# A change to a kernel

A Trainium2 kernel in raw Bass. Each change is traced through the code before it is run; then its result is given, and at the end why.

## The inputs

The reference program's inputs, by name, type and shape:

~~~text
L0_attn_a_x: float32 [2, 1024, 128]
L0_attn_a_Wq: float32 [128, 128]
L0_attn_a_Wk: float32 [128, 128]
L0_attn_a_Wv: float32 [128, 128]
L0_attn_a_Wo: float32 [128, 128]
L0_attn_b_fwd_a_logit: float32 [128]
L0_attn_b_fwd_Wx: float32 [128, 128]
L0_attn_b_fwd_bx: float32 [128]
L0_attn_b_fwd_Wgx: float32 [128, 128]
L0_attn_b_fwd_bgx: float32 [128]
L0_attn_b_fwd_Wga: float32 [128, 128]
L0_attn_b_fwd_bga: float32 [128]
L0_attn_b_fwd_Wo: float32 [128, 128]
L0_attn_b_fwd_bo: float32 [128]
L0_attn_b_bwd_a_logit: float32 [128]
L0_attn_b_bwd_Wx: float32 [128, 128]
L0_attn_b_bwd_bx: float32 [128]
L0_attn_b_bwd_Wgx: float32 [128, 128]
L0_attn_b_bwd_bgx: float32 [128]
L0_attn_b_bwd_Wga: float32 [128, 128]
L0_attn_b_bwd_bga: float32 [128]
L0_attn_b_bwd_Wo: float32 [128, 128]
L0_attn_b_bwd_bo: float32 [128]
L0_attn_b_ld_W: float32 [128, 128]
L0_attn_b_ld_b: float32 [128]
L0_ffn_weight: float32 [128, 128]
L0_ffn_alpha: float32 [1]
L0_ffn_bias: float32 [128]
L1_attn_a_Wq: float32 [128, 128]
L1_attn_a_Wk: float32 [128, 128]
L1_attn_a_Wv: float32 [128, 128]
L1_attn_a_Wo: float32 [128, 128]
L1_attn_a_bo: float32 [128]
L1_attn_b_W_query: float32 [16, 128, 8]
L1_attn_b_W_key: float32 [16, 128, 8]
L1_attn_b_W_val: float32 [16, 128, 8]
L1_attn_b_W_out: float32 [16, 8, 128]
L1_ffn_Wg: float32 [128, 8]
L1_ffn_We: float32 [128, 128]
L1_ffn_be: float32 [128]
~~~

## The kernel

This version passes the check below. Parts that the changes do not touch are left out, as marked.

~~~python
from contextlib import ExitStack
import numpy as np
import concourse.bass as bass
from concourse import mybir
ALU = mybir.AluOpType
ACT = mybir.ActivationFunctionType
AX = mybir.AxisListType
F32 = mybir.dt.float32
BF16 = mybir.dt.bfloat16
F16 = mybir.dt.float16
P = 128
B, S = 2, 1024
N = B * S
NC = N // 512
NT = N // P
# ... lines 16 to 25 left out
E = 8
# ... lines 27 to 43 left out
B_NAMES = ["f_a", "f_bx", "f_bgx", "f_bga", "f_bo", "b_a", "b_bx", "b_bgx", "b_bga", "b_bo", "ld_b",
           "ffn_b", "bo", "be", "alpha"]
WI = {n: i for i, n in enumerate(W_NAMES)}
BI = {n: i for i, n in enumerate(B_NAMES)}
def build(nc, xT, weights, biases, wg, out, stages=8):
    with ExitStack() as ctx:
        def sb(name, shape, dt=F32):
            return ctx.enter_context(nc.sbuf_tensor(name, shape, dt))
        def sem(name):
            return ctx.enter_context(nc.semaphore(name))
# ... lines 54 to 61 left out
        bank = [ctx.enter_context(nc.psum_tensor(f"bank{i}", [P, 512], F32)) for i in range(2)]
        wide = ctx.enter_context(nc.psum_tensor("wide", [P, 6, 512], F32))
        def bk(i):
            return wide[:, i, :] if i < 6 else bank[i - 6][:, :]
        x = sb("x", [P, N])
        xcsq = sb("xcsq", [P, 2 * N])
        xc, sq = xcsq[:, 0:N], xcsq[:, N:2 * N]
        xp = sb("xp", [P, B, PADW])
        W = sb("W", [P, len(W_NAMES), P])
        bias = sb("bias", [P, len(B_NAMES)])
        wgs = sb("wgs", [P, E])
        ident = sb("ident", [P, P])
        identb = sb("identb", [P, P], BF16)
        ones = sb("ones", [P, P])
        meanw = sb("meanw", [P, P])
        tri = sb("tri", [P, P])
        epsc = sb("epsc", [P, 1])
        keep = sb("keep", [P, E, NT])
        rank = sb("rank", [P, NT, E])
        maskq = sb("maskq", [P, WT, P], BF16)
# ... lines 82 to 88 stand in the diff
        eas = sb("eas", [P, 4])
        big = sb("big", [P, 7 * N])
        V = sb("V", [P, B * WT, H, D + 1])
        aT = sq
# ... lines 93 to 103 left out
        partf = big[:, 4 * N:4 * N + 3072].bitcast(BF16).rearrange("p (n i c) -> p n i c", n=2, i=3)
        of = big[:, 6 * N:6 * N + 512].rearrange("p (n c) -> p n c", n=4)
        denf = big[0:4 * H, 6 * N + 512:6 * N + 1024].rearrange("p (n c) -> p n c", n=4)
# ... lines 107 to 112 stand in the diff
        nmf = sb("nmf", [P, 4, 4])
        nms = sb("nms", [P, 4, 32], BF16)
        nmt = sb("nmt", [P, 4, 32], BF16)
# ... lines 116 to 132 left out
        rb = big[:, 3 * N:7 * N].rearrange("p (n t) -> p n t", n=2)
        rc = xcsq
        mgb = big[:, 4 * N:5 * N]
        me = sb("me", [P, NT, E])
        mw = sb("mw", [P, NT, E])
        moh = sb("moh", [P, NT * E])
        mloc = sb("mloc", [P, NT, E])
        mt1 = sb("mt1", [P, E, NT])
        mt2 = sb("mt2", [P, E, NT])
        mst = sb("mst", [P, 6, NT])
        mgate = sb("mgate", [P, NT])
# ... lines 144 to 146 left out
        q0_const = sem("q0_const")
        tw = sem("tw")
        tw_sum = sem("tw_sum")
# ... lines 150 to 157 stand in the diff
        part2, part3, part_v = sem("part2"), sem("part3"), sem("part_v")
        partw_out = [sem(f"partw_out{i}") for i in range(2)]
        q0_max = sem("q0_max")
# ... lines 161 to 181 left out
        g0v = sem("g0v")
        g0a = sem("g0a")
        at_out, o_mm = sem("at_out"), sem("o_mm")
# ... lines 185 to 197 stand in the diff
        def xnt(t):
            b, o = t // KT, HALF + P * (t % KT)
            return xp[:, b, o:o + P]
# ... lines 201 to 221 left out
            b, h = u // H, u % H
            return b, h // 2, 64 * (h % 2), h
        def place(i):
# ... lines 225 to 231 stand in the diff
        R_GELU2 = R_OUT + NC
# ... lines 233 to 238 stand in the diff
            for c in range(NC):
                sp.dma_start(xch(x, c), xT[:, 512 * c:512 * c + 512]).then_inc(x_loaded, 16)
                sp.wait_ge(x_loaded, 16 * (c + 1))
            sp.dma_start(W[:, :, :], weights).then_inc(w_loaded, 16)
            sp.dma_start(bias[:, :], biases).then_inc(w_loaded, 16)
            sp.dma_start(wgs[:, :], wg).then_inc(w_loaded, 16)
# ... lines 245 to 252 left out
            def windowed_attention():
                def store(b, k):
                    sp.wait_ge(part3, 2 * len(WG) * b + len(WG) * (2 - k))
                    for j, i in enumerate(ROW_PARTS[k]):
# ... lines 257 to 280 left out
                def batch_in(b):
# ... lines 282 to 284 left out
                    sp.dma_start(aT[:, S * b:S * b + S], ow_dram[b, :, 0:D, 0:S]).then_inc(w_in, 16)
# ... lines 286 to 328 left out
            def full_attention(layer):
# ... lines 330 to 360 left out
                def block_in(blk, c):
                    at = 512 * blk + P * c
                    sp.dma_start(aT[:, at:at + P], o_dram[blk, :, c, 0:D, :]).then_inc(o_in[blk], 16)
# ... lines 364 to 386 left out
            for stage in range(nst):
                if stage in (0, 4, 6):
                    layer = {0: 0, 4: 1, 6: 2}[stage]
# ... lines 390 to 393 left out
            for c in range(NC):
                sp.wait_ge(x_new, NC * (nst - 1) + c + 1)
                sp.dma_start(out[:, 512 * c:512 * c + 512], xch(x, c)).then_inc(stored, 16)
            sp.wait_ge(stored, 16 * NC)
        @block.gpsimd
        def _(pool):
            n = [0]
            def step(ins):
                n[0] += 1
                ins.then_inc(c_steps, 1)
                pool.wait_ge(c_steps, n[0])
            def select(v, op, fill, base, pattern, cm):
# ... lines 406 to 411 stand in the diff
            select(ident[:, :], ALU.not_equal, 1.0, 0, [[-1, P]], 1)
            step(pool.memset(xp[:, :, 0:HALF], 0.0))
            step(pool.memset(xp[:, :, HALF + S:PADW], 0.0))
            pool.drain().then_inc(ln_const, 1)
            pool.memset(onesb[:, :], 1.0).then_inc(ones_rows, 1)
            step(pool.memset(V[:, :, :, D:D + 1], 1.0))
            step(pool.memset(hmask[:, :], 1.0))
            select(hmask[:, :], ALU.is_ge, 0.0, 0, [[-D, H]], 1)
            select(hmask[:, :], ALU.is_ge, 0.0, D - 1, [[D, H]], -1)
            step(pool.memset(hmaskT[:, :, :], 1.0))
            select(hmaskT[:, :, :], ALU.is_equal, 0.0, 0, [[-1, H], [0, D + 1]], 1)
            step(pool.memset(s0[:, :, :, :], 0.0))
            pool.drain().then_inc(q0_const, 1)
            step(pool.memset(nms[:, :, :], 0.0))
            step(pool.memset(identb[:, :], 0.0))
            select(identb[:, :], ALU.not_equal, 1.0, 0, [[-1, P]], 1)
            step(pool.memset(maskq[:, :, :], 0.0))
# ... lines 429 to 432 left out
            step(pool.memset(maskk[:, :, :], 0.0))
# ... lines 434 to 439 left out
            step(pool.memset(tri[:, :], 1.0))
            select(tri[:, :], ALU.is_ge, 0.0, 0, [[1, P]], -1)
            step(pool.memset(keep[:, :, :], 1.0))
            step(pool.memset(keep[:, :, 0:1], 0.0))
            for e in range(E):
                step(pool.memset(rank[:, :, e:e + 1], float(E - e)))
            step(pool.memset(sel[:, :, :], 1.0))
            select(sel[:, :, :], ALU.is_ge, 0.0, 0, [[P, 4], [1, P]], -D)
            select(sel[:, :, :], ALU.is_ge, 0.0, D - 1, [[-P, 4], [-1, P]], D)
            step(pool.memset(selw[:, :, :], 0.0))
# ... lines 450 to 452 left out
            def split_shift(s, nm, rows):
                n = nm.shape[1]
                first, second = nms[0:rows, s % 4, 0:n], nms[0:rows, s % 4, n:2 * n]
                if s >= 4:
                    pool.wait_ge(nm_turned, s - 3)
# ... lines 458 to 505 stand in the diff
                pe.wait_ge(win_ready, 3)
                free = []
                m = 0
                for n, (kind, b, mov, cols, at) in enumerate(chunks()):
# ... lines 510 to 516 left out
                    if kind == "v":
                        for t in range(at, at + cols // P):
                            ins = mm(bk(n % CBUF)[:, (t - at) * P:(t - at + 1) * P], xwin[:, t // WT, t % WT, :], wn)
                        free.append(("v", n - m + 1))
                    else:
                        ins = mm(bk(n % CBUF)[:, 0:cols], wn, mov)
# ... lines 523 to 525 left out
            def project_full(layer):
                done = []
                for n, (kind, c, m) in enumerate(halves(layer)):
# ... lines 529 to 534 left out
                    pe.wait_ge(xn_ready, NC * (2 * layer + 2) + c + 1)
# ... lines 536 to 560 left out
            def zero_values():
                pe.wait_ge(g0v, 4)
                for b in range(B):
                    for t in range(WT):
                        ins = mm(bk(7)[0:H, 160 * b:160 * b + H * (D + 1)], s0t[:, b, t, :],
# ... lines 566 to 568 left out
            def zero_column():
                pe.wait_ge(g0v, 14)
                for b in range(B):
                    ins = mm(bk(7)[:, 400 + b:401 + b], z0[:, b, :, :].rearrange("p h d -> p (h d)"),
                             ones[0:H, 0:1])
                ins.then_inc(g0, 1)
            def keep_busy(count, o):
                cols = maskk[:, :, :].rearrange("p t k -> p (t k)")[:, 0:512]
                for _ in range(count):
                    mm(o, identb[:, :], cols)
            def windowed_attention():
                pe.wait_ge(part3, QK_W)
# ... lines 581 to 586 stand in the diff
                    n = len(WG) * u + g
                    t, k = WG[g]
                    if g == 0 and u % H % 4 < 2:
# ... lines 590 to 592 left out
                    mm(bk(g)[0:QT, 0:k * P], identb[0:QT, 0:QT],
                       maskq[0:QT, t:t + k, :].rearrange("p t k -> p (t k)"))
                def maximum(u, g, y):
# ... lines 596 to 598 left out
                    ins = mm(bk(g)[0:QT, (y - t) * P:(y - t + 1) * P], qopw[r:r + KR, p, q0:q0 + QT],
# ... lines 600 to 602 left out
                def mask_scores(u, g):
# ... lines 604 to 611 left out
                    mm(bk(3 + g)[:, 0:k * QT], identb[:, :], maskk[:, t:t + k, :].rearrange("p t k -> p (t k)"))
# ... lines 613 to 727 left out
            def project_out_window():
                pe.wait_ge(wx_read, len(WG) * UNITS)
                pe.wait_ge(moe_const, 1)
                for c in range(NC):
                    pe.wait_ge(w_rden, c // 2 + 1)
                    if c == 3:
                        pe.wait_ge(ws_exp, len(WG) * UNITS)
                    for j in range(4):
                        ins = mm(bk(c)[:, j * P:j * P + P], selw[:, 4 * (c % 2) + j, :], denw[:, c // 2, :])
# ... lines 737 to 744 stand in the diff
                pe.wait_ge(sc_exp, KT * SLOTS * layer)
                pe.wait_ge(pv_evac, UNITS + SLOTS * layer)
                pe.wait_ge(moe_const, 1)
                def spread(c):
                    pe.wait_ge(o_rden, NC * (layer - 1) + c + 1)
                    for j in range(4):
                        ins = mm(bk(c)[:, j * P:j * P + P], sel[:, j, :], rdenf[:, c, :])
# ... lines 752 to 768 stand in the diff
                for d in range(2):
                    p = "fb"[d]
                    for c in range(NC):
# ... lines 772 to 775 left out
                        mm(bk(c), w(p + "_x"), rg[:, 0, 512 * c:512 * c + 512]).then_inc(r_pe, 1)
                    for c in range(NC):
# ... lines 778 to 781 left out
                        mm(bk(4 + 2 * (n % 2)), w(p + "_gx"), u).then_inc(r_pe, 1)
                        mm(bk(5 + 2 * (n % 2)), w(p + "_ga"), u).then_inc(r_pe, 1)
                        n += 1
                pe.wait_ge(r_dve, R_SCAN)
                for c in range(NC):
                    mm(bk(c), w("f_o"), rg[:, 1, 512 * c:512 * c + 512], stop=False)
                    mm(bk(c), w("b_o"), rg[:, 2, 512 * c:512 * c + 512], start=False).then_inc(r_pe, 1)
# ... lines 789 to 811 stand in the diff
                    ternary()
# ... lines 813 to 842 stand in the diff
                    act.copy(xwin[:, b, :, P - 1:P],
                             xp[:, b, HALF:HALF + 1].unsqueeze(1).broadcast_to((P, WT, 1))).then_inc(win_ready, 1)
                def second(m, r, o):
                    act.wait_ge(residue, m + 1)
                    fn(o, r, ACT.Copy).then_inc(part2, 1)
                before = None
                m = 0
                for n, (kind, b, _, cols, at) in enumerate(chunks()):
                    src = bk(n % CBUF)[:, 0:cols]
                    act.wait_ge(proj_mm, n + 1)
                    if kind == "v":
                        fn(V[:, at:at + cols // P, :, 0:D], src.rearrange("p (t h d) -> p t h d", h=H, d=D),
                           ACT.Copy).then_inc(part_v, 1)
                    else:
                        if b and at == 0:
                            act.wait_ge(partw_out[int(kind == "q")], 96)
                        if kind == "k":
                            o = partk[:, :, at:at + cols]
                            fn(kf[:, b * KW + at:b * KW + at + cols], src, ACT.Copy)
                        else:
                            o = partq[:, :, at:at + cols]
                            if at == 0:
                                fn(q0f[:, b:b + 1], src[:, 0:1], ACT.Copy)
                        fn(o[:, 0, :], src, ACT.Copy).then_inc(part1, 1)
# ... lines 867 to 872 left out
            def project_full(layer):
                def second(k, c, m):
                    act.wait_ge(fp_res, m + 1)
                    fn(partf[:, k, 1, 512 * (c % 2):512 * (c % 2) + 512], res[:, m % 3, :],
                       ACT.Copy).then_inc(fp_second, 1)
                before = None
                for n, (kind, c, m) in enumerate(halves(layer), 3 * NC * (layer - 1)):
                    act.wait_ge(fp_mm, n + 1)
                    src = bk(4 + n % CBUF)
                    if kind == "v":
                        fn(V[:, 4 * c:4 * c + 4, :, 0:D], src.rearrange("p (t h d) -> p t h d", h=H, d=D),
                           ACT.Copy).then_inc(fp_v, 1)
                    else:
# ... lines 886 to 888 left out
                        fn(partf[:, k, 0, 512 * (c % 2):512 * (c % 2) + 512], src, ACT.Copy).then_inc(fp_first, 1)
# ... lines 890 to 906 left out
            def windowed_attention():
# ... lines 908 to 917 left out
                def values_out(u):
# ... lines 919 to 921 left out
                    fn(ow[:, u % 4, :], bk(6 + u % 2)[:, 0:OW], ACT.Copy).then_inc(pv_evac, 1)
# ... lines 923 to 928 left out
            def full_attention(layer):
                s0 = UNITS + (layer - 1) * SLOTS
                n0 = (layer - 1) * SLOTS
                def weights(i, t):
# ... lines 933 to 936 left out
                    fn(ptf[:, n % PTS, :], bk(4 + n % 3), ACT.Exp, scale=SCALE).then_inc(sc_exp, 1)
                def values_out(i):
# ... lines 939 to 942 left out
                    fn(of[:, s % 4, :], bk(7)[:, 0:P], ACT.Copy).then_inc(pv_evac, 1)
# ... lines 944 to 949 left out
            def recurrent():
                def r(ins):
                    ins.then_inc(r_act, 1)
                for c in range(NC):
                    act.wait_ge(xn_ready, NC * 2 + c + 1)
                    r(fn(rg[:, 0, 512 * c:512 * c + 512], xn(c), ACT.Gelu_apprx_tanh))
                fn(eas[:, 0:1], bcol("f_a"), ACT.Sigmoid).then_inc(ea_ready, 1)
                fn(eas[:, 1:2], bcol("b_a"), ACT.Sigmoid).then_inc(ea_ready, 1)
                for d in range(2):
                    p = "fb"[d]
                    for c in range(NC):
                        act.wait_ge(r_pe, 3 * NC * d + c + 1)
                        r(fn(rg[:, 1 + d, 512 * c:512 * c + 512], bk(c), ACT.Identity, bias=bcol(p + "_bx")))
                    for c in range(NC):
                        k = 2 * ((NC * d + c) % 2)
                        act.wait_ge(r_pe, 3 * NC * d + NC + 2 * c + 2)
                        r(fn(rb[:, 0, 512 * (NC * d + c):512 * (NC * d + c) + 512], bk(4 + k), ACT.Sigmoid, bias=bcol(p + "_bgx")))
                        r(fn(rb[:, 1, 512 * (NC * d + c):512 * (NC * d + c) + 512], bk(5 + k), ACT.Sigmoid, bias=bcol(p + "_bga")))
                for d in range(2):
                    for c in range(NC):
                        at = 512 * (NC * d + c)
                        act.wait_ge(r_dve, 2 * (NC * d + c) + 1)
                        r(fn(rc[:, at:at + 512], rb[:, 1, at:at + 512], ACT.Square))
                        act.wait_ge(r_act, R_SQ + 2 * (NC * d + c) + 1)
                        r(fn(rc[:, at:at + 512], rc[:, at:at + 512], ACT.Sqrt, scale=-1.0, bias=ones[:, 0:1]))
                for c in range(NC):
                    act.wait_ge(r_pe, 6 * NC + c + 1)
                    act.wait_ge(r_dve, R_HB)
                    r(fn(rg[:, 0, 512 * c:512 * c + 512], bk(c), ACT.Identity, scale=0.5, bias=eas[:, 3:4]))
                for c in range(NC):
                    act.wait_ge(r_dve, R_HB + c + 1)
                    r(fn(rb[:, 0, 512 * c:512 * c + 512], rg[:, 0, 512 * c:512 * c + 512], ACT.Gelu_apprx_tanh))
            def moe(k):
# ... lines 983 to 993 stand in the diff
                    windowed_attention()
                if stage == 2:
                    recurrent()
                if stage == 4 or stage == 6:
                    project_full(stage // 2 - 1)
                    full_attention(stage // 2 - 1)
                if stage == 5 or stage == 7:
                    moe(stage // 2 - 2)
        @block.vector
        def _(dve):
            def tt(o, a, b, op):
                return nc.vector.tensor_tensor(o, a, b, op)
            def spread(y, column):
                return tt(diag[:, y, :, :], ident[:, :].unsqueeze(1).broadcast_to((P, 4, P)),
# ... lines 1008 to 1029 stand in the diff
                dve.wait_ge(tw_sum, 1)
                nc.vector.tensor_scalar(ts_[:, 1:2], bk(6)[:, 0:1], 1.0 / (P * P), 0.7,
                                        ALU.mult, ALU.mult).then_inc(tw, 1)
                dve.wait_ge(tw, 2)
                nc.vector.tensor_scalar(ts_[:, 2:3], ts_[:, 1:2], -1.0, None, ALU.mult).then_inc(tw, 1)
                dve.wait_ge(tw, 3)
                nc.vector.tensor_scalar(tg[:, 0, :], w("tern"), ts_[:, 1:2], bcol("alpha"), ALU.is_gt, ALU.mult)
                nc.vector.tensor_scalar(tg[:, 1, :], w("tern"), ts_[:, 2:3], bcol("alpha"), ALU.is_lt,
                                        ALU.mult).then_inc(tw, 1)
                dve.wait_ge(tw, 4)
                tt(tern[:, :], tg[:, 0, :], tg[:, 1, :], ALU.subtract).then_inc(tw, 1)
            def project_window():
                for b in range(B):
                    dve.wait_ge(xn_ready, NC)
# ... lines 1044 to 1046 left out
                def third(m, r, o):
                    dve.wait_ge(part2, m + 1)
                    tt(o[:, 2, :], r, o[:, 1, :], ALU.subtract).then_inc(part3, 1)
                before = None
                m = 0
                for n, (kind, b, _, cols, at) in enumerate(chunks()):
                    if kind != "v":
                        o, r = (partk if kind == "k" else partq)[:, :, at:at + cols], res[:, m % CBUF, 0:cols]
# ... lines 1055 to 1057 left out
                        tt(r, bk(n % CBUF)[:, 0:cols], o[:, 0, :], ALU.subtract).then_inc(residue, 1)
# ... lines 1059 to 1064 left out
            def project_full(layer):
                def third(k, c, m):
                    dve.wait_ge(fp_second, m + 1)
                    o = partf[:, k, :, 512 * (c % 2):512 * (c % 2) + 512]
                    tt(o[:, 2, :], res[:, m % 3, :], o[:, 1, :], ALU.subtract).then_inc(fp_third, 1)
                before = None
                for n, (kind, c, m) in enumerate(halves(layer), 3 * NC * (layer - 1)):
                    if kind != "v":
# ... lines 1073 to 1076 left out
                        tt(res[:, m % 3, :], bk(4 + n % CBUF), partf[:, k, 0, 512 * (c % 2):512 * (c % 2) + 512],
                           ALU.subtract).then_inc(fp_res, 1)
# ... lines 1079 to 1087 left out
            def zero_maximum(b):
# ... lines 1089 to 1095 left out
                nc.vector.tensor_reduce(s0s[:, b, 0:1], q0x[:, b, :], AX.X, ALU.max).then_inc(q0_max, 1)
                dve.wait_ge(q0_max, 2 + 2 * b)
                nc.vector.tensor_scalar(s0s[:, b, 1:2], s0s[:, b, 0:1], -SCALE, None, ALU.mult).then_inc(g0v, 1)
# ... lines 1099 to 1102 left out
            def zero_divide():
                dve.wait_ge(g0, 4)
                k = 4
                for b in range(B):
                    tt(o0[:, b, :, :], bk(7)[0:H, 160 * b:160 * b + H * (D + 1)].rearrange("p (h d) -> p h d", h=H),
                       hmaskT[:, :, :], ALU.mult).then_inc(g0v, 1)
                    dve.wait_ge(g0v, k + 1)
                    nc.vector.tensor_reduce(o0s[:, b, :], o0[:, b, :, :].rearrange("p h d -> p d h"), AX.X,
                                            ALU.add).then_inc(g0v, 1)
                    dve.wait_ge(g0v, k + 2)
                    nc.vector.reciprocal(s0s[:, b, 2:3], o0s[:, b, D:D + 1]).then_inc(g0v, 1)
                    dve.wait_ge(g0v, k + 3)
                    nc.vector.tensor_scalar(o0s[:, b, 0:D], o0s[:, b, 0:D], s0s[:, b, 2:3], None,
                                            ALU.mult).then_inc(g0v, 1)
                    dve.wait_ge(g0v, k + 4)
                    tt(z0[:, b, :, :], hmaskT[:, :, 0:D], o0s[:, b, 0:D].unsqueeze(1).broadcast_to((H, H, D)),
                       ALU.mult).then_inc(g0v, 1)
# ... lines 1120 to 1128 left out
            def windowed_attention():
                def maximum(u, g):
                    t, k = WG[g]
                    dve.wait_ge(wx_ready, len(WG) * u + g + 1)
                    nc.vector.tensor_reduce(nmw[0:QT, u % 4, t:t + k],
                                            bk(g)[0:QT, 0:k * P].rearrange("p (t k) -> p t k", k=P),
                                            AX.X, ALU.max, negate=True).then_inc(wx_read, 1)
                def reciprocal(b):
                    dve.wait_ge(w_den, 16 * (b + 1))
                    nc.vector.reciprocal(denw[:, b, :], denw[:, b, :]).then_inc(w_rden, 1)
# ... lines 1139 to 1175 left out
            def reciprocal(layer, blk):
                dve.wait_ge(o_den, 16 * (NC * (layer - 1) + blk + 1))
                d = denf[:, blk, :]
                if layer == 1:
                    nc.vector.tensor_scalar(d, d, DEN_EPS, None, ALU.add).then_inc(o_eps, 1)
                    dve.wait_ge(o_eps, blk + 1)
                nc.vector.reciprocal(rdenf[:, blk, :], d).then_inc(o_rden, 1)
            def add_projection(layer, stage):
                for c in range(NC):
# ... lines 1185 to 1189 left out
                    tt(xch(aT, c), xch(aT, c), bk(c), ALU.mult).then_inc(at_out, 1)
# ... lines 1191 to 1194 left out
                for c in range(NC):
                    dve.wait_ge(o_mm, NC * layer + c + 1)
                    if layer == 1:
                        nc.vector.scalar_tensor_tensor(xch(x, c), bk(4 + c), bcol("bo"), xch(x, c), ALU.add,
                                                       ALU.add).then_inc(x_new, 1)
                    else:
                        tt(xch(x, c), bk(4 + c), xch(x, c), ALU.add).then_inc(x_new, 1)
            def ffn(k):
                for c in range(NC):
                    dve.wait_ge(f_mm, NC * k + c + 1)
                    nc.vector.scalar_tensor_tensor(xch(x, c), bk(4 + c), bcol("ffn_b"), xch(x, c), ALU.add,
                                                   ALU.add).then_inc(x_new, 1)
            def recurrent():
# ... lines 1208 to 1220 left out
                for d in range(2):
                    for c in range(NC):
# ... lines 1223 to 1226 left out
                        r(tt(g, g, rc[:, at:at + 512], ALU.mult))
                for d in range(2):
                    for b in range(B):
                        at = N * d + S * b
                        dve.wait_ge(r_dve, 2 * 2 * NC + 2 * NC)
                        a, g, h = rb[:, 1, at:at + S], rb[:, 0, at:at + S], rg[:, 1 + d, S * b:S * b + S]
                        if d:
                            a, g, h = a[:, ::-1], g[:, ::-1], h[:, ::-1]
                        r(nc.vector.tensor_tensor_scan(h, a, g, 0.0, ALU.mult, ALU.add))
                assert n[0] == R_SCAN, n[0]
                r(tt(eas[:, 2:3], bcol("f_bo"), bcol("b_bo"), ALU.add))
                dve.wait_ge(r_dve, n[0])
                r(nc.vector.tensor_scalar(eas[:, 3:4], eas[:, 2:3], 0.5, None, ALU.mult))
                assert n[0] == R_HB
                for c in range(NC):
                    dve.wait_ge(r_act, R_OUT + c + 1)
                    y = rg[:, 0, 512 * c:512 * c + 512]
                    r(tt(y, y, xn(c), ALU.add))
                for c in range(NC):
                    dve.wait_ge(r_pe, 7 * NC + c + 1)
                    y = rb[:, 1, 512 * c:512 * c + 512]
                    r(nc.vector.scalar_tensor_tensor(y, bk(4 + c), bcol("ld_b"), xn(c), ALU.add, ALU.add))
                    dve.wait_ge(r_dve, n[0])
                    tt(xch(x, c), y, xch(x, c), ALU.add).then_inc(x_new, 1)
            def moe(k):
                n = [0]
                def m(ins):
# ... lines 1254 to 1266 stand in the diff
                m(tt(me[:, :, :], me[:, :, :], wide8(mst[:, 2, :]), ALU.mult))
                m(nc.vector.tensor_reduce(mst[:, 3, :], me[:, :, :], AX.X, ALU.max))
                m(tt(mw[:, :, :], me[:, :, :], wide8(mst[:, 3, :]), ALU.is_equal))
                m(tt(mw[:, :, :], mw[:, :, :], rank[:, :, :], ALU.mult))
# ... lines 1271 to 1283 stand in the diff
                m(tt(mgate[:, :], mst[:, 5, :], mst[:, 3, :], ALU.mult))
                for c in range(NC):
                    if c >= 2:
# ... lines 1287 to 1297 stand in the diff
            for stage in range(nst):
                layernorm(stage)
                if stage == 0:
# ... lines 1301 to 1306 stand in the diff
                if stage in (1, 3):
                    ffn(stage // 2)
                if stage == 2:
                    recurrent()
                if stage == 4 or stage == 6:
                    full = stage // 2 - 1
                    project_full(full)
                    full_attention(full)
                    add_projection(full, stage)
                if stage == 5 or stage == 7:
                    moe(stage // 2 - 2)
def kernel(**inputs):
# ... lines 1319 to 1325 left out
    ws = {"wq0": a["L0_attn_a_Wq"].T, "wk0": a["L0_attn_a_Wk"].T, "wv0": a["L0_attn_a_Wv"].T,
          "wo0": a["L0_attn_a_Wo"].T, "ld": a["L0_attn_b_ld_W"], "tern": a["L0_ffn_weight"].T,
          "wq1": a["L1_attn_a_Wq"].T, "wk1": a["L1_attn_a_Wk"].T, "wv1": a["L1_attn_a_Wv"].T,
          "wo1": a["L1_attn_a_Wo"].T, "wq2": rows("L1_attn_b_W_query"), "wk2": rows("L1_attn_b_W_key"),
          "wv2": rows("L1_attn_b_W_val"), "wo2": a["L1_attn_b_W_out"].reshape(P, P), "we": a["L1_ffn_We"], **rec}
    bs = {f"{p}_{n}": a[f"L0_attn_b_{q}_{m}"] for p, q in (("f", "fwd"), ("b", "bwd"))
          for n, m in (("a", "a_logit"), ("bx", "bx"), ("bgx", "bgx"), ("bga", "bga"), ("bo", "bo"))}
    bs.update(ld_b=a["L0_attn_b_ld_b"], ffn_b=a["L0_ffn_bias"], bo=a["L1_attn_a_bo"], be=a["L1_ffn_be"],
# ... lines 1334 to 1346 left out
~~~

## The check

Each version is built for the chip and then run in the instruction-level simulator with its race detector on. The run must end, and the outputs must be finite and agree with the reference within bounds. A version can fail by a data race, a semaphore race, a deadlock, NaN or inf, wrong values, a read of memory that it has not written, or a refusal by the build. The simulator fills memory that was never written with NaN and refuses most reads of bytes that still belong to an earlier tile.

## Change 1, to the kernel above

~~~diff
--- before.py
+++ after.py
@@ -82,7 +82,12 @@
         maskk = sb("maskk", [P, WT, QT], BF16)
         hmask = sb("hmask", [P, H])
         hmaskT = sb("hmaskT", [H, H, D + 1])
-        ln_s = sb("ln_s", [P, 2, NT])
+        rowsel = sb("rowsel", [P, P])
+        mrow = sb("mrow", [P, 512])
+        mtmp = sb("mtmp", [P, 512])
+        wmean = sb("wmean", [P, 5])
+        wsum = sb("wsum", [P, 5])
+        bmean = sb("bmean", [P, 1])
         tern = sb("tern", [P, P])
         tg = sb("tg", [P, 2, P])
         ts_ = sb("ts_", [P, 4])
@@ -107,6 +112,7 @@
         rdenf = big[0:4 * H, 6 * N + 1024:6 * N + 1536].rearrange("p (n c) -> p n c", n=4)
         res = sb("res", [P, 3, 512])
         diag = res[:, 0:2, :].rearrange("p n (t c) -> p n t c", c=P)
+        ln_std_s, ln_rstd_s = xc[:, 0:512], xc[:, 512:1024]
         KQs = sb("KQs", [P, PAIRS * B * QW], BF16)
         qopw = KQs[:, :].rearrange("p (n c) -> p n c", n=PAIRS)
         qop = KQs[:, 0:PAIRS * N].rearrange("p (n c) -> p n c", n=PAIRS)
@@ -150,8 +156,11 @@
         ea_ready = sem("ea_ready")
         x_new = sem("x_new")
         ln_mean, ln_cent, ln_sq, ln_var = sem("ln_mean"), sem("ln_cent"), sem("ln_sq"), sem("ln_var")
-        ln_std, ln_rstd, ln_diag = sem("ln_std"), sem("ln_rstd"), sem("ln_diag")
+        ln_std, ln_rstd = sem("ln_std"), sem("ln_rstd")
         ln_b, xn_ready = sem("ln_b"), sem("xn_ready")
+        w_sum, w_scaled, w_centred = sem("w_sum"), sem("w_scaled"), sem("w_centred")
+        b_mean, b_centred, b_sum = sem("b_mean"), sem("b_centred"), sem("b_sum")
+        mt_mm, mt_evac, mt_add, mt_spread = sem("mt_mm"), sem("mt_evac"), sem("mt_add"), sem("mt_spread")
         win_ready = sem("win_ready")
         proj_mm = sem("proj_mm")
         part1, residue = sem("part1"), sem("residue")
@@ -185,13 +194,15 @@
         f_mm = sem("f_mm")
         r_pe, r_act, r_dve, r_pool = sem("r_pe"), sem("r_act"), sem("r_dve"), sem("r_pool")
         m_pe, m_act, m_dve, m_y = sem("m_pe"), sem("m_act"), sem("m_dve"), sem("m_y")
-        stored = sem("stored")
+        x_out, stored = sem("x_out"), sem("stored")
         def w(name):
             return W[:, WI[name], :]
         def bcol(name):
             return bias[:, BI[name]:BI[name] + 1]
         def xch(t, c):
             return t[:, 512 * c:512 * c + 512]
+        def quarters(t):
+            return t.rearrange("p (g q) -> p g q", g=4)
         def xn(c):
             b, o = c // 2, HALF + 512 * (c % 2)
             return xp[:, b, o:o + 512]
@@ -225,7 +236,9 @@
             blk, h = i // H, i % H
             return blk // 2, blk % 2, h // 2, 64 * (h % 2), h
         nst = min(stages, 8)
-        LN_MEAN, LN_STD = (0, 1, 0, 1), (2, 0, 2, 1)
+        MEANS = {0: 0, 6: 1}
+        TRACK = 0
+        CENTRED = ("wo0", "ld", "wo1", "wo2")
         R_U, R_G = [NC, 4 * NC], [2 * NC, 5 * NC]
         R_SQ = 7 * NC
         R_OUT = R_SQ + 4 * NC
@@ -233,6 +246,7 @@
         R_SCAN = 6 * NC + 2 * B
         R_HB = R_SCAN + 2
         M_PE, M_ACT, M_DVE = 3 + 2 * NC, 1 + NC, 17 + NC
+        WE, GATE = (5, 7, 2, 3), (0, 1, 4, 6)
         block = ctx.enter_context(nc.Block())
         @block.sync
         def _(sp):
@@ -406,6 +420,9 @@
                 step(pool.affine_select(out=v, in_=v, compare_op=op, fill=fill, base=base, pattern=pattern,
                                         channel_multiplier=cm))
             step(pool.memset(meanw[:, :], 1.0 / P))
+            step(pool.memset(rowsel[:, :], 0.0))
+            for g in range(4):
+                step(pool.memset(rowsel[32 * g:32 * g + 1, :], 1.0))
             step(pool.memset(epsc[:, :], LN_EPS))
             step(pool.memset(ones[:, :], 1.0))
             step(pool.memset(ident[:, :], 0.0))
@@ -458,48 +475,87 @@
                 pool.tensor_copy(first, nm).then_inc(nm_first, 1)
                 pool.wait_ge(nm_first, s + 1)
                 pool.tensor_tensor(second, nm, first, ALU.subtract).then_inc(nm_split, 1)
+            def add_means(t):
+                pool.wait_ge(mt_evac, t + 1)
+                pool.tensor_tensor(mrow[:, :], mrow[:, :], mtmp[:, :], ALU.add).then_inc(mt_add, 1)
             if nst > 0:
                 for u in range(UNITS):
                     pool.wait_ge(wx_read, len(WG) * (u + 1))
                     split_shift(u, nmw[0:QT, u % 4, :], QT)
+            for t in range(1, min(nst, 4)):
+                add_means(t)
             for layer in (1, 2):
                 if nst > 2 * layer + 2:
+                    add_means(2 * layer + 2)
                     for i in range(SLOTS):
                         n = (layer - 1) * SLOTS + i
                         pool.wait_ge(mx_read, 4 * (n + 1))
                         split_shift(UNITS + n, nmf[:, n % 4, :], P)
+                    if nst > 2 * layer + 3:
+                        add_means(2 * layer + 3)
         @block.tensor
         def _(pe):
             def mm(o, l, r, start=True, stop=True, **kw):
                 return nc.tensor.matmul(o, l, r, start=start, stop=stop, **kw)
-            def layernorm(k):
+            def track(c, i, chunk):
+                for g in range(4):
+                    ins = mm(bk(TRACK)[32 * g:32 * g + 32, P * c:P * c + P], wmean[:, i:i + 1].broadcast_to((P, 32)),
+                             chunk[:, P * g:P * g + P])
+                if c == NC - 1:
+                    ins.then_inc(mt_mm, 1)
+            def layernorm(k, tracked, after=None):
                 def mean(c):
                     if k == 0:
                         pe.wait_ge(x_loaded, 16 * (c + 1))
                     else:
                         pe.wait_ge(x_new, NC * (k - 1) + c + 1)
                     if c >= 2:
-                        pe.wait_ge(ln_cent, NC * k + c - 1)
-                    mm(bk(LN_MEAN[c]), meanw[:, :], xch(x, c)).then_inc(ln_mean, 1)
+                        pe.wait_ge(ln_cent, NC * MEANS[k] + c - 1)
+                    for g in range(4):
+                        ins = mm(bk(TRACK)[32 * g:32 * g + 32, P * c:P * c + P], meanw[:, 0:32],
+                                 xch(x, c)[:, P * g:P * g + P])
+                    if c == NC - 1:
+                        ins.then_inc(mt_mm, 1)
+                    mm(bk(6 + c % 2), meanw[:, :], xch(x, c)).then_inc(ln_mean, 1)
                 def variance(c):
                     pe.wait_ge(ln_sq, NC * k + c + 1)
-                    if c:
-                        pe.wait_ge(ln_std, NC * k + c)
-                    for t in range(4 * c, 4 * c + 4):
-                        ins = mm(bk(3)[:, t:t + 1], sq[:, P * t:P * t + P], meanw[:, 0:1])
+                    if c >= 2:
+                        pe.wait_ge(ln_std, NC * k + c - 1)
+                    for g in range(4):
+                        ins = mm(bk(4 + c % 2)[32 * g:32 * g + 32, 0:P], meanw[:, 0:32], xch(sq, c)[:, P * g:P * g + P])
                     ins.then_inc(ln_var, 1)
                 def spread(c):
-                    pe.wait_ge(ln_diag, NC * k + c + 1)
-                    if c == 2:
-                        pe.wait_ge(xn_ready, NC * k + 1)
-                    mm(bk(LN_STD[c]), ones[:, :], res[:, c % 2, :]).then_inc(ln_b, 1)
+                    pe.wait_ge(ln_rstd, NC * k + c + 1)
+                    if c == 0:
+                        pe.wait_ge(mt_evac, tracked + 1)
+                    else:
+                        pe.wait_ge(xn_ready, NC * k + c)
+                    for g in range(4):
+                        ins = mm(bk(g)[:, P * c:P * c + P], rowsel[32 * g:32 * g + 32, :],
+                                 ln_rstd_s[32 * g:32 * g + 32, P * c:P * c + P])
+                    ins.then_inc(ln_b, 1)
                 if k == 6:
                     pe.wait_ge(m_act, M_ACT)
-                for step, c in ((mean, 0), (mean, 1), (variance, 0), (mean, 2), (variance, 1), (spread, 0),
-                                (mean, 3), (variance, 2), (spread, 1), (variance, 3), (spread, 2), (spread, 3)):
-                    step(c)
+                if k in MEANS:
+                    for step, c in ((mean, 0), (mean, 1), (variance, 0), (mean, 2), (variance, 1), (mean, 3)):
+                        step(c)
+                else:
+                    variance(0)
+                    variance(1)
+                spread(0)
+                variance(2)
+                spread(1)
+                variance(3)
+                spread(2)
+                if after:
+                    after(0)
+                spread(3)
+                if after:
+                    for c in range(1, NC):
+                        after(c)
             def ternary():
                 pe.wait_ge(tw, 1)
+                mm(bk(6)[:, 8:11], meanw[:, :], bias[:, BI["ld_b"]:BI["ld_b"] + 3]).then_inc(b_mean, 1)
                 mm(bk(6)[:, 0:1], ones[:, :], ts_[:, 0:1]).then_inc(tw_sum, 1)
             def project_window():
                 pe.wait_ge(xn_ready, NC)
@@ -581,6 +637,7 @@
                 pe.wait_ge(part_v, CHUNKS_W - QK_W)
                 pe.wait_ge(win_const, 1)
                 pe.wait_ge(tw, 2)
+                pe.wait_ge(b_sum, 1)
                 keep_busy(2, bk(6))
                 keep_busy(20, bk(7))
                 def mask_maximum(u, g):
@@ -737,8 +794,10 @@
                     ins.then_inc(rb_mm, 1)
                 pe.wait_ge(pv_evac, UNITS)
                 pe.wait_ge(g0v, 16)
+                pe.wait_ge(w_centred, 5)
                 for c in range(NC):
                     pe.wait_ge(at_out, c + 1)
+                    track(c, 0, xch(aT, c))
                     mm(bk(4 + c), w("wo0"), xch(aT, c)).then_inc(o_mm, 1)
             def project_out(layer):
                 pe.wait_ge(mx_read, 4 * SLOTS * layer)
@@ -752,17 +811,21 @@
                     ins.then_inc(rb_mm, 1)
                 def project(c):
                     pe.wait_ge(at_out, NC * layer + c + 1)
+                    track(c, 1 + layer, xch(aT, c))
                     mm(bk(4 + c), w("wo%d" % layer), xch(aT, c)).then_inc(o_mm, 1)
                 for c in range(NC):
                     spread(c)
                     if c:
                         project(c - 1)
                 project(NC - 1)
-            def ffn(k):
-                pe.wait_ge(tw, 5)
-                for c in range(NC):
-                    pe.wait_ge(xn_ready, NC * (1 + 2 * k) + c + 1)
-                    mm(bk(4 + c), tern[:, :], xn(c)).then_inc(f_mm, 1)
+            def ffn(k, c):
+                if c == 0:
+                    pe.wait_ge(tw, 5)
+                pe.wait_ge(xn_ready, NC * (1 + 2 * k) + c + 1)
+                mm(bk(4 + c), tern[:, :], xn(c)).then_inc(f_mm, 1)
+                if c == NC - 1:
+                    for j in range(NC):
+                        track(j, 4, xn(j))
             def recurrent():
                 pe.wait_ge(xn_ready, NC * 3)
                 n = 0
@@ -789,23 +852,43 @@
                 for c in range(NC):
                     pe.wait_ge(r_act, R_GELU2 + c + 1)
                     mm(bk(4 + c), w("ld"), rb[:, 0, 512 * c:512 * c + 512]).then_inc(r_pe, 1)
+                for c in range(NC):
+                    track(c, 1, rb[:, 0, 512 * c:512 * c + 512])
+            def logits(k, c):
+                pe.wait_ge(xn_ready, NC * (5 + 2 * k) + c + 1)
+                for t in range(4 * c, 4 * c + 4):
+                    ins = mm(bk(4)[:, t * E:(t + 1) * E], xnt(t), wgs[:, :])
+                if c == NC - 1:
+                    ins.then_inc(m_pe, 1)
             def moe(k):
-                pe.wait_ge(xn_ready, NC * (6 + 2 * k))
-                for t in range(NT):
-                    ins = mm(bk(0)[:, t * E:(t + 1) * E], xnt(t), wgs[:, :])
-                ins.then_inc(m_pe, 1)
-                for c in range(NC):
-                    mm(bk(4 + c), w("we"), xn(c)).then_inc(m_pe, 1)
+                def expert(c):
+                    mm(bk(WE[c]), w("we"), xn(c)).then_inc(m_pe, 1)
+                if k:
+                    pe.wait_ge(mt_add, 7)
+                    for c in range(NC):
+                        for g in range(4):
+                            ins = mm(bk(g)[:, P * c:P * c + P], rowsel[32 * g:32 * g + 32, :],
+                                     mrow[32 * g:32 * g + 32, P * c:P * c + P])
+                    ins.then_inc(mt_spread, 1)
+                expert(0)
+                expert(1)
                 pe.wait_ge(moe_const, 1)
                 pe.wait_ge(m_dve, M_DVE * k + 10)
-                mm(bk(1)[:, 0:P], tri[:, :], moh[:, :]).then_inc(m_pe, 1)
-                mm(bk(2)[:, 0:P], ones[:, :], moh[:, :]).then_inc(m_pe, 1)
+                mm(bk(6)[:, 0:P], tri[:, :], moh[:, :]).then_inc(m_pe, 1)
+                mm(bk(6)[:, P:2 * P], ones[:, :], moh[:, :]).then_inc(m_pe, 1)
+                if k:
+                    pe.wait_ge(x_out, NC)
+                expert(2)
+                expert(3)
                 for c in range(NC):
                     pe.wait_ge(m_dve, M_DVE * k + 17 + c + 1)
-                    mm(bk(c), ones[:, :], res[:, c % 2, :]).then_inc(m_pe, 1)
+                    if c == 0:
+                        pe.wait_ge(m_act, M_ACT * k + 2)
+                    mm(bk(GATE[c]), ones[:, :], res[:, c % 2, :]).then_inc(m_pe, 1)
             pe.wait_ge(ln_const, 1)
             for stage in range(nst):
-                layernorm(stage)
+                if stage in (0, 2):
+                    layernorm(stage, stage)
                 if stage == 0:
                     pe.wait_ge(w_loaded, 48)
                     project_window()
@@ -813,30 +896,52 @@
                     windowed_attention()
                     project_out_window()
                 if stage in (1, 3):
-                    ffn(stage // 2)
+                    layernorm(stage, stage, lambda c: ffn(stage // 2, c))
                 if stage == 2:
                     recurrent()
                 if stage == 4 or stage == 6:
+                    layernorm(stage, stage)
                     project_full(stage // 2 - 1)
                     full_attention(stage // 2 - 1)
                     project_out(stage // 2 - 1)
                 if stage == 5 or stage == 7:
+                    layernorm(stage, stage, lambda c: logits(stage // 2 - 2, c))
                     moe(stage // 2 - 2)
         @block.scalar
         def _(act):
             def fn(o, i, f, **kw):
                 return nc.scalar.activation(o, i, f, **kw)
-            def layernorm(k):
+            def layernorm(k, tracked):
+                def square(c):
+                    if k in MEANS:
+                        act.wait_ge(ln_cent, NC * MEANS[k] + c + 1)
+                    else:
+                        act.wait_ge(x_new, NC * (k - 1) + c + 1)
+                    fn(xch(sq, c), xch(x, c), ACT.Square).then_inc(ln_sq, 1)
                 def root(c):
                     act.wait_ge(ln_var, NC * k + c + 1)
-                    fn(ln_s[:, 0, 4 * c:4 * c + 4], bk(3)[:, 4 * c:4 * c + 4], ACT.Sqrt,
-                       bias=epsc[:, 0:1]).then_inc(ln_std, 1)
-                for c in range(NC):
-                    act.wait_ge(ln_cent, NC * k + c + 1)
-                    fn(xch(sq, c), xch(xc, c), ACT.Square).then_inc(ln_sq, 1)
-                    if c > 0:
-                        root(c - 1)
-                root(NC - 1)
+                    fn(ln_std_s[:, P * c:P * c + P], bk(4 + c % 2)[:, 0:P], ACT.Sqrt, bias=epsc[:, 0:1]).then_inc(ln_std, 1)
+                def keep_means():
+                    act.wait_ge(mt_mm, tracked + 1)
+                    if tracked >= 2:
+                        act.wait_ge(mt_add, tracked - 1)
+                    fn(mtmp[:, :] if tracked else mrow[:, :], bk(TRACK), ACT.Copy).then_inc(mt_evac, 1)
+                square(0)
+                square(1)
+                if k in MEANS:
+                    root(0)
+                    square(2)
+                    root(1)
+                    square(3)
+                    keep_means()
+                else:
+                    keep_means()
+                    root(0)
+                    square(2)
+                    root(1)
+                    square(3)
+                root(2)
+                root(3)
             def project_window():
                 act.wait_ge(xn_ready, NC)
                 for b in range(B):
@@ -983,11 +1088,11 @@
                 act.wait_ge(m_dve, M_DVE * k + 2)
                 fn(me[:, :, :], me[:, :, :], ACT.Exp).then_inc(m_act, 1)
                 for c in range(NC):
-                    act.wait_ge(m_pe, M_PE * k + 7 + c + 1)
-                    fn(xch(mgb, c), bk(c), ACT.Copy).then_inc(m_act, 1)
+                    act.wait_ge(m_pe, M_PE * k + (2 + c if c < 2 else 4 + c))
+                    fn(xch(mgb, c), bk(WE[c]), ACT.Identity, bias=bcol("be")).then_inc(m_act, 1)
             act.wait_ge(ln_const, 1)
             for stage in range(nst):
-                layernorm(stage)
+                layernorm(stage, stage)
                 if stage == 0:
                     project_window()
                     query_zero()
@@ -1008,22 +1113,40 @@
                           column.unsqueeze(2).broadcast_to((P, 4, P)), ALU.mult)
             def layernorm(k):
                 def centre(c):
-                    dve.wait_ge(ln_mean, NC * k + c + 1)
-                    tt(xch(xc, c), xch(x, c), bk(LN_MEAN[c]), ALU.subtract).then_inc(ln_cent, 1)
+                    dve.wait_ge(ln_mean, NC * MEANS[k] + c + 1)
+                    tt(xch(x, c), xch(x, c), bk(6 + c % 2), ALU.subtract).then_inc(ln_cent, 1)
                 def rstd(c):
                     dve.wait_ge(ln_std, NC * k + c + 1)
-                    r = ln_s[:, 1, 4 * c:4 * c + 4]
-                    nc.vector.reciprocal(r, ln_s[:, 0, 4 * c:4 * c + 4]).then_inc(ln_rstd, 1)
-                    dve.wait_ge(ln_rstd, NC * k + c + 1)
-                    if c >= 2:
-                        dve.wait_ge(ln_b, NC * k + c - 1)
-                    spread(c % 2, r).then_inc(ln_diag, 1)
+                    nc.vector.reciprocal(ln_rstd_s[:, P * c:P * c + P], ln_std_s[:, P * c:P * c + P]).then_inc(ln_rstd, 1)
                 def normalise(c):
                     dve.wait_ge(ln_b, NC * k + c + 1)
-                    tt(xn(c), xch(xc, c), bk(LN_STD[c]), ALU.mult).then_inc(xn_ready, 1)
-                for step, c in ((centre, 0), (centre, 1), (centre, 2), (rstd, 0), (centre, 3), (rstd, 1),
-                                (normalise, 0), (rstd, 2), (normalise, 1), (rstd, 3), (normalise, 2), (normalise, 3)):
+                    tt(quarters(xn(c)), quarters(xch(x, c)), wide[:, 0:4, P * c:P * c + P], ALU.mult).then_inc(xn_ready, 1)
+                if k in MEANS:
+                    for c in range(NC):
+                        centre(c)
+                for step, c in ((rstd, 0), (rstd, 1), (normalise, 0), (rstd, 2), (normalise, 1), (rstd, 3),
+                                (normalise, 2), (normalise, 3)):
                     step(c)
+            def centre_weights():
+                for i, name in enumerate(CENTRED + ("tern",)):
+                    if name == "tern":
+                        dve.wait_ge(tw, 5)
+                    v = tern[:, :] if name == "tern" else w(name)
+                    nc.vector.tensor_reduce(wsum[:, i:i + 1], v, AX.X, ALU.add).then_inc(w_sum, 1)
+                dve.wait_ge(w_sum, 5)
+                nc.vector.tensor_scalar(wmean[:, :], wsum[:, :], 1.0 / P, None, ALU.mult).then_inc(w_scaled, 1)
+                dve.wait_ge(w_scaled, 1)
+                for i, name in enumerate(CENTRED + ("tern",)):
+                    v = tern[:, :] if name == "tern" else w(name)
+                    nc.vector.tensor_scalar(v, v, wmean[:, i:i + 1], None, ALU.subtract).then_inc(w_centred, 1)
+            def centre_biases():
+                dve.wait_ge(b_mean, 1)
+                m = bk(6)[:, 8:11]
+                nc.vector.tensor_reduce(bmean[:, :], m, AX.X, ALU.add)
+                b = bias[:, BI["ld_b"]:BI["ld_b"] + 3]
+                tt(b, b, m, ALU.subtract).then_inc(b_centred, 1)
+                dve.wait_ge(b_centred, 1)
+                tt(bmean[:, :], bmean[:, :], bk(6)[:, 9:10], ALU.add).then_inc(b_sum, 1)
             def ternary():
                 nc.vector.tensor_reduce(ts_[:, 0:1], w("tern"), AX.X, ALU.add,
                                         apply_absolute_value=True).then_inc(tw, 1)
@@ -1254,13 +1377,23 @@
                     n[0] += 1
                     ins.then_inc(m_dve, 1)
                     dve.wait_ge(m_dve, M_DVE * k + n[0])
-                logits = bk(0)[:, 0:NT * E].rearrange("p (t e) -> p t e", e=E)
+                logits = bk(4)[:, 0:NT * E].rearrange("p (t e) -> p t e", e=E)
+                def true_x(c):
+                    if c == 0:
+                        dve.wait_ge(mt_spread, 1)
+                        dve.wait_ge(b_sum, 1)
+                    v = quarters(xch(x, c))
+                    nc.vector.scalar_tensor_tensor(v, wide[:, 0:4, P * c:P * c + P], bmean[:, 0:1], v, ALU.add,
+                                                   ALU.add).then_inc(x_out, 1)
                 def wide8(t):
                     return t.unsqueeze(2).broadcast_to((P, NT, E))
                 dve.wait_ge(moe_const, 1)
                 dve.wait_ge(m_pe, M_PE * k + 1)
                 m(nc.vector.tensor_reduce(mst[:, 0, :], logits, AX.X, ALU.max))
                 m(tt(me[:, :, :], logits, wide8(mst[:, 0, :]), ALU.subtract))
+                if k:
+                    true_x(0)
+                    true_x(1)
                 dve.wait_ge(m_act, M_ACT * k + 1)
                 m(nc.vector.tensor_reduce(mst[:, 1, :], me[:, :, :], AX.X, ALU.add))
                 m(nc.vector.reciprocal(mst[:, 2, :], mst[:, 1, :]))
@@ -1271,13 +1404,16 @@
                 m(nc.vector.tensor_reduce(mst[:, 4, :], mw[:, :, :], AX.X, ALU.max))
                 onehot = moh[:, :].rearrange("p (t e) -> p t e", e=E)
                 m(tt(onehot, mw[:, :, :], wide8(mst[:, 4, :]), ALU.is_equal))
-                dve.wait_ge(m_pe, M_PE * k + 7)
-                m(nc.vector.tensor_copy(mt1[:, :, :], bk(2)[:, 0:P].rearrange("p (t e) -> p e t", e=E)))
+                if k:
+                    true_x(2)
+                    true_x(3)
+                dve.wait_ge(m_pe, M_PE * k + 5)
+                m(nc.vector.tensor_copy(mt1[:, :, :], bk(6)[:, P:2 * P].rearrange("p (t e) -> p e t", e=E)))
                 m(nc.vector.tensor_tensor_scan(mt2[:, :, :].rearrange("p e t -> p (e t)"),
                                                keep[:, :, :].rearrange("p e t -> p (e t)"),
                                                mt1[:, :, :].rearrange("p e t -> p (e t)"), 0.0, ALU.mult, ALU.add))
                 m(tt(mt2[:, :, :], mt2[:, :, :], mt1[:, :, :], ALU.subtract))
-                m(tt(mloc[:, :, :], bk(1)[:, 0:P].rearrange("p (t e) -> p t e", e=E),
+                m(tt(mloc[:, :, :], bk(6)[:, 0:P].rearrange("p (t e) -> p t e", e=E),
                      mt2[:, :, :].rearrange("p e t -> p t e"), ALU.add))
                 m(nc.vector.scalar_tensor_tensor(mloc[:, :, :], mloc[:, :, :], float(CAP), onehot, ALU.is_le, ALU.mult))
                 m(nc.vector.tensor_reduce(mst[:, 5, :], mloc[:, :, :], AX.X, ALU.add))
@@ -1287,11 +1423,13 @@
                         dve.wait_ge(m_pe, M_PE * k + 7 + c - 1)
                     m(spread(c % 2, mgate[:, 4 * c:4 * c + 4]))
                 assert n[0] == M_DVE, n[0]
+                if k:
+                    dve.wait_ge(x_out, NC)
                 for c in range(NC):
                     dve.wait_ge(m_act, M_ACT * k + 2 + c)
+                    dve.wait_ge(m_pe, M_PE * k + 7 + c + 1)
                     y = xch(xc, c)
-                    nc.vector.scalar_tensor_tensor(y, bk(4 + c), bcol("be"), xch(mgb, c), ALU.add,
-                                                   ALU.mult).then_inc(m_y, 1)
+                    tt(y, bk(GATE[c]), xch(mgb, c), ALU.mult).then_inc(m_y, 1)
                     dve.wait_ge(m_y, NC * k + c + 1)
                     tt(xch(x, c), y, xch(x, c), ALU.add).then_inc(x_new, 1)
             dve.wait_ge(ln_const, 1)
@@ -1301,6 +1439,8 @@
                     dve.wait_ge(w_loaded, 48)
                     project_window()
                     ternary()
+                    centre_biases()
+                    centre_weights()
                     zero_heads()
                     windowed_attention()
                     add_projection(0, 0)
~~~

### Trace

**1. The diff, hunk by hunk.**
- Buffers: `ln_s` goes. `rowsel`, `mrow`, `mtmp`, `wmean`, `wsum` and `bmean` arrive. `ln_std_s` and `ln_rstd_s` alias `xc[:, 0:1024]`.
- Semaphores: `ln_diag` goes. The `w_*`, `b_*`, `mt_*` families and `x_out` arrive.
- Constants: `MEANS = {0: 0, 6: 1}`, `TRACK = 0`, `WE = (5, 7, 2, 3)`, `GATE = (0, 1, 4, 6)`.
- Pool: builds `rowsel`; `add_means` sums `mtmp` into `mrow`.
- PE layernorm: means only at stages 0 and 6, in banks 6/7 plus row means in bank 0; variance in banks 4/5; spread in banks 0 to 3; an `after` callback.
- PE stages: `track` in the projections, ffn and recurrent; a bias mean in bank 6; moe banks reassigned.
- ACT: `square` reads `x`; `root` and `keep_means`; expert evacuation adds `be`.
- DVE: centres `x` in place, centres weights and biases, `true_x` in the last moe, gate multiply from PSUM.

**2. Does the row layout agree between writer and reader?** Variance writes `bk(4 + c % 2)[32 * g:32 * g + 32, 0:P]` for g = 0..3, so all 128 partitions are filled before `root` reads them. The 32 rows of a group are equal, and `rowsel` has a one only in row 32g. Spread therefore puts tokens 128g.. of chunk c in bank g, columns 128c.., which `wide[:, 0:4, P * c:P * c + P]` reads against `quarters(xn(c))`. Row tile g always goes to bank g, so within spread no two row tiles share a bank. Starts of 0, 32, 64 and 96 are legal tile positions.

**3. Do the tracked counts line up?** `mt_mm` rises once each at LN0, stage 0 projection, ffn 1, recurrent, ffn 3, projection 4, LN6 and projection 6: eight in all. `keep_means` for k waits `mt_mm` ≥ k+1, giving 1 through 8, each from the right source. Stage 5 has no track, and LN6's mean supplies that term. Pool adds t = 1..7, matching `mt_add` 7.

**4. Can Pool's successive adds to `mrow` race?** Add 2 waits `mt_evac` ≥ 3. ACT gives that only after `act.wait_ge(mt_add, tracked - 1)`, here 1, so add 1 has completed. A middle trip, t = 4: evac 4 waited `mt_add` 3. This chain also protects `mtmp` from being overwritten.

**5. Are the weights and biases centred before use?** PE waits `w_centred` 5 before `wo0`, and every later centred weight follows on that queue. `wmean` indices 0 to 4 match the names used by `track`. `ld_b, ffn_b, bo` are adjacent columns 10 to 12. `bmean` gets ffn's mean a second time from column 9, as ffn runs twice. DVE reads bank 6 after `tw_sum`; PE's next bank 6 write waits `b_sum`. No wait here depends on something later.

**6. Does `track` overwrite bank 0 under a reader?** In the stage 0 projection, `pe.wait_ge(at_out, c + 1)` precedes it; at c = 0 DVE has finished with bank 0. In ffn, track follows the c = 3 wait on `xn_ready`, so normalise is done with banks 0 to 3. In recurrent, ACT has read `bk(0)` before the `R_GELU2` waits. Spread 0 waits `mt_evac`. These close.

**7. Are banks 4 and 5 safe across the `after` callback?** `ffn(0)` writes bank 4 after spread 2, which waited `ln_rstd` for c = 2, hence `root(2)`. Bank 5 follows spread 3, hence `root(3)`. Variance 0 and 1 wait on squares that wait on `x_new` for chunks 0 and 1, whose DVE reads of banks 4 and 5 are finished. The `sq` alias with `aT` closes likewise: `track(c)` precedes the matmul carrying `o_mm`.

**8. Do moe's counts fit?** `m_pe` goes: logits 1, experts 2 and 3, tri 4, ones 5, experts 6 and 7, gates 8 to 11; `M_PE` = 11. ACT waits 2, 3, 6, 7; DVE waits 1, 5 and 8 to 11. DVE's `onehot` is its 10th step, `mgate` the 17th, and the four spreads make 21. `true_x` needs only `mt_spread` and `b_sum`, so PE's wait on `x_out` ends.

**9. Who still reads moe's gate banks when stage 6 begins?** In moe(0), PE writes gate 3 to `bk(GATE[3])`, bank 6, raising `m_pe` to 11. DVE's last loop reads gates in order: banks 0, 1, 4, then 6, with `x_new` rising 21, 22, 23, 24. PE's next work is LN6.

LN6 first waits `pe.wait_ge(m_act, M_ACT)`, that is 5, which shows only that ACT evacuated the experts. Then `mean(0)` waits `pe.wait_ge(x_new, NC * (k - 1) + c + 1)` = 21. The `c >= 2` wait on `ln_cent` does not apply. It writes bank 0, which is safe because gate 0 was read before 21, and then `mm(bk(6 + c % 2), meanw[:, :], xch(x, c))`: all 512 columns of bank 6.

At `x_new` = 21, DVE still has chunks 1, 2 and 3 to do. Its read `tt(y, bk(GATE[c]), ...)` at c = 3 comes before `x_new` 24, and nothing PE waited on follows that read.

**10. Could another wait order it?** PE's in-order matmuls put the gate 3 write before the mean write, but say nothing about DVE's read. `centre(0)` comes later on DVE, after the whole moe loop, and waits on the mean; it holds back `mean(2)`, not `mean(0)`. The removed code used `LN_MEAN` banks 0 and 1, with gates in `bk(c)`, so the same chunk wait covered the overlap there; moving means to 6 and a gate to 6 lost it. The Trainium skill's PSUM page says a TensorE write and a VectorE read of one bank and quadrant at once is a collision, so bank-level ordering is required.

**11. Remaining places.** `mean(1)` uses bank 7, whose expert 1 is covered by `m_act` 5. In moe(1), experts 2 and 3 wait `x_out`, and no layernorm follows. No new operand puts PSUM on Pool, and each new DVE instruction has one PSUM input.

**12. Forecast.** The unordered pair on bank 6, LN6's `mean(0)` write against DVE's gate 3 read, exists on every schedule. Corrupted gate values for chunk 3 would be a consequence, but the race detector should meet the unordered access first. The expected failure is a data race in PSUM.

Verdict before the run: it fails with a data race (chance of passing: 4 in 100).

### Result

The version failed with a data race.

~~~text
PsumBankConflict: PSUM bank conflict (core 0): DVE READ(bank0) and the earlier PE WRITE(bank0) both use PSUM bank 0, partitions 0-31, and nothing orders them: the earlier instruction is PE instruction #5008 and engine DVE is only synchronized with PE instructions through #5003.
Prior Instruction I-9207 :  PE Matmult out=[dt.float32@bank0_set:[[512, 128], [1, 512]]] in=[dt.float32@x_set:[[2048, 128], [1, 512]], dt.float32@meanw_set:[[128, 128], [1, 128]]] start_tensor_calc=True stop_tensor_calc=True tile_size=(128, 128) tile_position=(0, 0)  update:S[ln_mean]++1
Current Instruction I-19757 : DVE TensorTensor wait:S[m_pe]>=11 out=[dt.float32@xcsq_set+1536:[[4096, 128], [1, 512]]] in=[dt.float32@bank0_set:[[512, 128], [1, 512]], dt.float32@big_set+9728:[[14336, 128], [1, 512]]] op=AluOpType.mult  update:S[m_y]++1
~~~

## Trying a fix

Step 9 found this: the message's tensor `bank0` is `bk(6)`, PE I-9207 with `S[ln_mean]` is `mean(0)`, and DVE I-19757 waiting `m_pe` >= 11 is the gate 3 read. Gate 3 needs a bank that the early means avoid; bank 5 is free after `m_act` 2.

~~~diff
--- before.py
+++ after.py
@@ -247,5 +247,5 @@
         R_HB = R_SCAN + 2
         M_PE, M_ACT, M_DVE = 3 + 2 * NC, 1 + NC, 17 + NC
-        WE, GATE = (5, 7, 2, 3), (0, 1, 4, 6)
+        WE, GATE = (5, 7, 2, 3), (0, 1, 4, 5)
         block = ctx.enter_context(nc.Block())
         @block.sync
~~~

Gate 3 enters bank 5 after `act`'s expert 0 read, which the existing `m_act` wait covers. LN6 next writes that bank in `variance(1)`, behind `ln_sq`, `centre(1)` and so the whole moe loop on DVE. The tri and ones reads of bank 6 precede `x_new` 21, so both early means are clear. No count or buffer size changes. The remaining risk is a fault in stage 6 or 7 that this race hid, or one in left-out lines. Chance of passing: 88 in 100.

The patched version passed the check.

The pass confirms that gate 3 in bank 5 leaves the checker no unordered pair on that run; the patched version was not run on a chip. The patch cures the fault. The existing wait for `m_act` `M_ACT * k + 2` covers expert 0's read, and `variance(1)` comes behind `centre(1)`. No wait is added and no part of the change is given up. The printed lines show no other place to mend.

## Why change 1 failed

The deciding rule is in the Trainium skill's PSUM page: two engines on one bank and quadrant must be ordered. Before the change ACT read all four gates out of PSUM, and LN6's wait for `M_ACT` covered those reads directly. The page says that a collision raises an error and mostly gives the reader wrong data. Apart from a collision, by the code, a mean that lands before the read replaces the gate values. The fault is therefore real on a chip too, though neither version was run on one.

The trace in hindsight. The forecast before the run of change 1 was right. Step 9 decided it, by setting `x_new` 21 against the gate 3 read that comes before 24. Step 10's "the same chunk wait covered the overlap there" holds, but only by way of ACT. In the removed code `fn(xch(mgb, c), bk(c), ACT.Copy).then_inc(m_act, 1)` read each gate, and DVE's `dve.wait_ge(m_act, M_ACT * k + 2 + c)` came before that chunk's `x_new`. `pe.wait_ge(m_act, M_ACT)` counted five increments: one for the Exp and four for the gates. In the change the same five cover the Exp and the experts, and the gate reads moved to DVE without a matching wait.

Step 4's "evac 4 waited `mt_add` 3" is one off as a count of `mt_evac`: the wait for `mt_add` 3 comes at `tracked` = 4, before the fifth increment, and the fourth increment waited for 2. The step's conclusion stands, since add 4 waits for that fifth increment. The remaining counts hold on recounting: eight `mt_mm`, seven adds, 11 `m_pe`, 21 `m_dve`. Step 11's "one PSUM input" should read at most one: the instructions of `centre_weights` have none. The patched version's pass shows that the checker met no other fault on that run.

To carry over. When a change moves a PSUM bank's reader to another engine, or reassigns banks between adjacent stages, check that the waits before the next stage's first write cover that bank's last reader, directly or through a chain of waits, and not only an earlier chunk's read or another engine's.
